# A change to a kernel

A Trainium2 kernel in raw Bass. Each change is traced through the code before it is run; then its result is given, and at the end why.

## The inputs

The reference program's inputs, by name, type and shape:

~~~text
L0_attn_x: float32 [8, 512, 512]
L0_attn_qkv_w: float32 [1536, 512]
L0_attn_qkv_norm_w: float32 [512]
L0_attn_proj_w: float32 [512, 512]
L0_attn_proj_norm_w: float32 [512]
L0_attn_norm_w: float32 [512]
L0_attn_s: float32 [16]
L0_ffn_W1: float32 [2048, 512]
L0_ffn_W2: float32 [512, 2048]
L0_ffn_W3: float32 [2048, 512]
~~~

## The kernel

This version passes the check below. Parts that the changes do not touch are left out, as marked.

~~~python
from contextlib import ExitStack
import numpy as np
import concourse.bass as bass
from concourse import mybir
ALU = mybir.AluOpType
ACT = mybir.ActivationFunctionType
AX = mybir.AxisListType
F32 = mybir.dt.float32
F16 = mybir.dt.float16
I32 = mybir.dt.int32
P = 128
EXPONENT = 0x7F800000
LN_EPS = 1e-5
RMS_EPS = float(np.finfo(np.float32).eps)
OUT_NORM_EPS = 1e-6
TINY = 1e-30
X_SCALE = 2.0 ** 11
W_SCALE = 2.0 ** 15
QKV_SCALE = 2.0 ** 6
SCORE_SCALE = 2.0 ** -20
def macaron_kernel(nc, x, qkv_w, qkv_norm_w, proj_w, proj_norm_w, norm_w, s, w1, w2, w3, out):
    B, T, D = x.shape
    H = w1.shape[0]
    HEADS = s.shape[0]
    HD = D // HEADS
    TT = T // P
    KT = D // P
    HT = H // P
    HG = P // HD
    GROUPS = HEADS // HG
    QKV_T = 3 * D // P
    PROJ_T = D // P
    QK_SCALE = float(HD) ** -0.5
    STAGES = 4
    FOURTHS = 4
    BUTTERFLIES = HT.bit_length() - 1
    assert (D, T, HG, QKV_T, PROJ_T, HT) == (512, 512, 4, 12, 4, 16)
    HID_SCALE = W_SCALE / D
    ctx = ExitStack()
    with ctx:
        def sb(name, shape, dt=F32):
            return ctx.enter_context(nc.sbuf_tensor(name, shape, dt))
        def sem(name):
            return ctx.enter_context(nc.semaphore(name))
# ... lines 45 to 63 left out
        at, offsets, start = {}, {}, 0
# ... lines 65 to 68 left out
        x1 = at["x1"].rearrange("p (t d) -> p t d", t=TT)
        x2 = at["x2"].rearrange("p (t d) -> p t d", t=TT)
# ... lines 71 to 73 left out
        BLOCKS = 3
# ... lines 75 to 81 left out
        parts_dram = nc.dram_tensor("parts_dram", [2, 2, P, 2, T], F16, kind="Internal").ap()
        x1_dram = nc.dram_tensor("x1_dram", [2, P, TT, D], F32, kind="Internal").ap()
        x2_dram = nc.dram_tensor("x2_dram", [2, P, TT, D], F32, kind="Internal").ap()
        res = work[:, offsets["qs"]:offsets["qs"] + TT * D].rearrange("p (t d) -> p t d", t=TT)
        def values(buffer):
            return buffer.rearrange("p t d -> p (t d)").bitcast(F16).rearrange("p (t g a e) -> p t g a e", t=TT, g=GROUPS, a=2)
# ... lines 88 to 98 left out
        w_parts = [hid[:, 0], hid[:, 1]] + [cent[:, b].bitcast(F16).rearrange("p (a d) -> p a d", a=2) for b in (1, 2)]
        keep = ([wqkv[:].rearrange("p k d -> p (k d)")[:, 2 * T * i:2 * T * (i + 1)] for i in range(6)]
                + [wproj[:].rearrange("p k d -> p (k d)")[:, 2 * T * i:2 * T * (i + 1)] for i in range(2)]
                + [at["x1"].bitcast(F16)[:, 2 * T * i:2 * T * (i + 1)] for i in range(4)]
                + [work[:, first + KT * H + T * i:first + KT * H + T * (i + 1)].bitcast(F16) for i in range(2)])
        first_hid = [v.rearrange("p (a t) -> p a t", a=2) for v in keep] + [hid[:, 0], hid[:, 1]]
        ident = sb("ident", [P, P])
        ident16 = sb("ident16", [P, P], F16)
# ... lines 107 to 130 left out
        o_scale = sb("o_scale", [P, 1])
        proj_scale = sb("proj_scale", [P, 1])
        stat = sb("stat", [P, 2 * TT, 6])
        mean = sb("mean", [P, TT])
        ms = sb("ms", [P, 3, 2 * TT])
# ... lines 136 to 138 left out
        def bank(name):
            return ctx.enter_context(nc.psum_tensor(name, [P, 512], F32))
        g_bank, l_bank = bank("g_bank"), bank("l_bank")
        d_bank = [bank(f"d_bank{t}") for t in range(TT)]
        a_bank = [bank("a_bank0"), bank("a_bank1")]
        had_bank = [g_bank, l_bank]
        a_bank16 = [b[:].bitcast(F16).rearrange("p (a k t) -> p a k t", a=2, k=KT) for b in a_bank]
        x_loaded, y_stored = sem("x_loaded"), sem("y_stored")
        g_ready, l_ready, d_ready = sem("g_ready"), sem("l_ready"), sem("d_ready")
        d_step = sem("d_step")
        gate_ready, hfull_ready = sem("gate_ready"), sem("hfull_ready")
        hi_ready, lo_ready = sem("hi_ready"), sem("lo_ready")
        res_done = sem("res_done")
        a_ready = [sem("a_ready0"), sem("a_ready1")]
        a_free = [sem("a_free0"), sem("a_free1")]
        ln_stats, ln_small, ln_veps, ln_rstd = sem("ln_stats"), sem("ln_small"), sem("ln_veps"), sem("ln_rstd")
        ln_cent, ln_norm = sem("ln_cent"), sem("ln_norm")
        ln_hi, ln_lo = sem("ln_hi"), sem("ln_lo")
        flipped = [sem("flipped0"), sem("flipped1")]
        q_hi, q_lo, q_dec = sem("q_hi"), sem("q_lo"), sem("q_dec")
        q_stored, k_stored = sem("q_stored"), sem("k_stored")
        q_moved, k_moved = sem("q_moved"), sem("k_moved")
        x1_stored, x1_back, x2_stored, x2_back = sem("x1_stored"), sem("x1_back"), sem("x2_stored"), sem("x2_back")
        k_hi, k_lo, kd_hi, kd_lo = sem("k_hi"), sem("k_lo"), sem("kd_hi"), sem("kd_lo")
        sc_hi, sc_lo = sem("sc_hi"), sem("sc_lo")
        o_stats, o_scaled, o_small = sem("o_stats"), sem("o_scaled"), sem("o_small")
        state_done = sem("state_done")
        rows_loaded, x_next_loaded = sem("rows_loaded"), sem("x_next_loaded")
        w_loaded = [sem(f"w_loaded{b}") for b in range(STAGES)]
        w2_loaded = [sem(f"w2_loaded{t}") for t in range(KT)]
        qst_loaded = sem("qst_loaded")
        wst_loaded = [sem(f"wst_loaded{q}") for q in range(FOURTHS)]
        pool_const, dve_const, act_const = sem("pool_const"), sem("dve_const"), sem("act_const")
        pool_chain, dve_chain = sem("pool_chain"), sem("dve_chain")
        w_ss, w_sc = sem("w_ss"), sem("w_sc")
        w_hi, w_lo = sem("w_hi"), sem("w_lo")
        w_turned = [sem(f"w_turned{b}") for b in range(4)]
        w2_ss, w2_but, w2_tops, w2_all, w2_f = sem("w2_ss"), sem("w2_but"), sem("w2_tops"), sem("w2_all"), sem("w2_f")
        w2_had, w2_hi, w2_lo = sem("w2_had"), sem("w2_hi"), sem("w2_lo")
        q_sum, q_all, q_scales, q_scaled, q_tern = (sem("q_sum"), sem("q_all"), sem("q_scales"), sem("q_scaled"),
                                                    sem("q_tern"))
        decay_numbers, decay_rates, decay_exp = sem("decay_numbers"), sem("decay_rates"), sem("decay_exp")
        decay_top, decay_fit = sem("decay_top"), sem("decay_fit")
        def feed_forward(i, which, slots, base=0):
            steps = [("begin", i)]
            for j in range(HT):
                steps += [("gate", j)] + slots.get(base + 3 * j, []) + [("lin", j)] + slots.get(base + 3 * j + 1, [])
                if j:
                    steps += [("down", j - 1)]
                steps += [("low", j)] + slots.get(base + 3 * j + 2, [])
            return steps + [("down", HT - 1)] + [("resid", (which, t)) for t in range(TT)]
        def turned_steps(which):
            pre = [("stat", which)] + [("prep", (which, t)) for t in range(3)]
            tr0 = [("turn", (which, 0)), ("prep", (which, 3)), ("turn", (which, 1))]
            tr1 = [("turn", (which, 2)), ("turn", (which, 3))]
            return pre, tr0, tr1
        def norm_steps(which):
            pre = [("stat", which), ("prep", (which, 0))]
            tr0 = [("split", (which, 0)), ("prep", (which, 1)), ("split", (which, 1)), ("prep", (which, 2))]
            tr1 = [("split", (which, 2)), ("prep", (which, 3)), ("split", (which, 3))]
            return pre, tr0, tr1
        def add(slots, at, steps):
            slots.setdefault(at, []).extend(steps)
        def attention_slots(slots, b, period, lead):
            for g in range(GROUPS):
                add(slots, b - lead, [("q", g)])
                add(slots, b - lead + 1, [("qlow", g), ("k", g)])
                add(slots, b - lead + 2, [("klow", g)])
                if g == 0:
                    add(slots, b - 3, [("v", 0), ("v", 1)])
                    add(slots, b - 2, [("v", 2), ("v", 3)])
                add(slots, b - 1, [("kturn", g)])
                add(slots, b, [("score", (g, 0))])
                add(slots, b + 1, [("kv", g), ("score", (g, 1)), ("state", g)])
                for c in range(TT):
                    add(slots, b + 2 + c, [("pv", (g, c))] + ([("score", (g, c + 2))] if c < TT - 2 else []))
                end = b + 2 + TT
                b += period
            add(slots, end + 1, [("ostat", 0), ("ostat", 1)])
            add(slots, end + 2, [("ostat", 2), ("ostat", 3)])
            pre, tr0, tr1 = norm_steps("o")
            add(slots, end + 3, pre)
            add(slots, end + 4, tr0)
            add(slots, end + 5, tr1 + [("fetch", 0)])
            add(slots, end + 7, [("proj", 0), ("proj", 1)])
            add(slots, end + 8, [("proj", 2), ("proj", 3), ("keep", 0)])
            return end + 8
        def norm_slots(slots, at, which, gap=2):
            steps = norm_steps(which)
            for i in range(3):
                add(slots, at + gap * i, steps[i])
        def first_slots():
            slots = {}
            norm_slots(slots, 0, "qkv", 1)
            add(slots, 3, [("early", 0)])
            attention_slots(slots, 8, 8, 4)
            norm_slots(slots, 13, "third")
            return slots
        def middle_slots(last):
            slots = {}
            norm_slots(slots, 0, "ffn2")
            norm_slots(slots, 6, "qkv")
            at = attention_slots(slots, 18, 14, 6)
            add(slots, at - 2, [("back", 0)])
            if last:
                norm_slots(slots, at + 2, "ffn2x")
                norm_slots(slots, at + 8, "qkv7")
            else:
                norm_slots(slots, at + 4, "ffn1")
            return slots
        def last_slots():
            slots = {}
            at = attention_slots(slots, 4, 8, 4)
            add(slots, at - 2, [("back", 0)])
            norm_slots(slots, at + 1, "ffn2", 1)
            assert at + 3 <= 3 * HT - 2
            return slots
        SCALED = [slice(0, 1), slice(1, 2)] + [slice(j, j + 2) for j in range(2, HT, 2)]
        def scaled(j):
            return 1 + next(n for n, js in enumerate(SCALED) if j < js.stop)
        W2_SUMS, Q_SUMS = (0, 1, 3, 4, 6, 7, 9, 10), (4, 8, 11, 14)
        def first_steps():
            pre, tr0, tr1 = turned_steps("ffn1")
            steps = [("begin", 0), ("wsum", 0), ("wscale", 0), pre[0], ("wprep", 0), ("wprep", 1)]
            steps += pre[1:] + [("wsum", 1)] + tr0 + tr1 + [("wscale", 1), ("wprep", 2), ("wprep", 3)]
            steps += [("wsum", 2), ("wsum", 3), ("wscale", 2)]
            flies = [(t, st) for t in range(KT) for st in range(BUTTERFLIES)]
            n_pre, n_tr0, n_tr1 = norm_steps("next")
            for j in range(HT):
                steps += [("gate", j)]
                if j < HT - 2:
                    steps += [("wprep", 2 * j + 4)]
                if j < HT - 4:
                    steps += [("wsum", j + 4)]
                steps += [("lin", j)]
                if j < HT - 2:
                    steps += [("wprep", 2 * j + 5)]
                if j < HT - 4 and j % 2:
                    steps += [("wscale", (j + 5) // 2)]
                if j in W2_SUMS:
# ... lines 279 to 301 left out
            for j in range(HT):
                steps += [("down", j)] + slots.get(j, [])
            return steps + [("resid", ("ffn1", t)) for t in range(TT)]
        FIRST = first_steps()
        WITH_FIRST_ATTENTION = feed_forward(0, "ffn1", first_slots())
        MIDDLE = feed_forward(0, "ffn1", middle_slots(False)) + feed_forward(1, "ffn2", middle_slots(False), 3 * HT)
        LAST_MIDDLE = feed_forward(0, "ffn1", middle_slots(True)) + feed_forward(1, "ffn2", middle_slots(True), 3 * HT)
        WITH_LAST_ATTENTION = feed_forward(0, "ffn2", last_slots())
        LAST = feed_forward(0, "ffn2", {10: [("back", 0)]})
        def bank_use(step, arg):
            if step == "turn":
                return arg[1] % 2, 2
            if step == "v":
                return arg % 2, 2
            if step == "proj":
                return arg % 2, 1
            if step in ("w2turn", "qturn"):
                return arg % 2, 1
            if step == "pv":
                return (1, 1) if arg[1] == 0 else None
            return {"q": (0, 1), "k": (0, 1), "score": (0, 1), "kturn": (1, 1), "kv": (1, 1)}.get(step)
        def count_uses(steps):
            fills, copies, uses, before = [0, 0], [0, 0], {}, {}
            for step, arg in steps:
                before[step, arg] = tuple(copies)
                use = bank_use(step, arg)
                if use:
                    uses[step, arg] = (use[0], fills[use[0]])
                    fills[use[0]] += 1
                    copies[use[0]] += use[1]
                elif step == "pv":
                    uses[step, arg] = uses["pv", (arg[0], 0)]
            return uses, before, tuple(fills), tuple(copies)
        USES = {id(x): count_uses(x)
                for x in (FIRST, WITH_FIRST_ATTENTION, MIDDLE, LAST_MIDDLE, WITH_LAST_ATTENTION, LAST)}
        class FeedForward:
            def __init__(self, n, which, batch, x):
                self.n, self.which, self.batch, self.x, self.source = n, which, batch, x, None
        class Place:
            def __init__(self, steps, fills, copies, norms, ffns, attn=0):
                self.steps, self.ffns, self.attn, self.fills, self.copies = steps, ffns, attn, fills, copies
                self.uses, self.before, self.all_fills, self.all_copies = USES[id(steps)]
# ... lines 344 to 356 left out
            def filled(self, step, arg):
                b, n = self.uses[step, arg]
                return b, self.fills[b] + (n + 1)
            def copied(self, step, arg, b):
                return self.copies[b] + self.before[step, arg][b]
            def after(self):
                return ([a + n for a, n in zip(self.fills, self.all_fills)],
                        [a + n for a, n in zip(self.copies, self.all_copies)])
        def known_zero(v):
            return isinstance(v, int) and v <= 0
        PLAN = [(FIRST, 0, (("ffn1", 0, xt),)), (WITH_FIRST_ATTENTION, 0, (("ffn1", 1, xt),))]
# ... lines 368 to 370 left out
        def program(eng, run):
            counts, n = ([0, 0], [0, 0]), 0
            norms = dict.fromkeys(("all", "ln", "ffn1", "qkv", "o", "ffn2"), 0)
            for steps, attn, ffns in PLAN:
                ffns = [FeedForward(n + i, *f) for i, f in enumerate(ffns)]
                n += len(ffns)
                place = Place(steps, *counts, norms, ffns, attn)
                run(place)
                counts = place.after()
        def norm_source(which):
            return {"ffn1": xin, "next": x_next, "third": x1, "qkv": x1, "qkv7": x1}.get(which, x2)
        def norm_target(steps, which):
            return {"ffn2": xt, "ffn2x": yt, "third": yt, "qkv": zt, "qkv7": zt, "o": zt}.get(which, xt if steps is FIRST else yt)
        def flips(m, t):
            return 16 * (2 * (m - 1) + t // 2 + 1)
        def hidden(place, j):
            return first_hid[j] if place.steps is FIRST else hid[:, j % 2]
        block = ctx.enter_context(nc.Block())
        @block.sync
        def _(sp):
            def load_chunk(j):
                for m, mat in enumerate((w1, w3)):
                    sp.dma_start(stage[:, j % STAGES, m, :], mat[P * j:P * (j + 1), :]).then_inc(w_loaded[j % STAGES], 16)
            def quarter(q):
                src = qkv_w[q * D:(q + 1) * D, :] if q < 3 else proj_w
                return src.rearrange("(c p) d -> p c d", p=P)
            def load_half(q, half):
                rows_h = slice(2 * half, 2 * half + 2)
                sp.dma_start(qst[:, rows_h, :], quarter(q)[:, rows_h, :]).then_inc(qst_loaded, 16)
            def load_w2(t, half):
                cols = slice(half * H // 2, (half + 1) * H // 2)
                sp.dma_start(w2n[:, t, cols], w2[P * t:P * (t + 1), cols]).then_inc(w2_loaded[t], 16)
# ... lines 403 to 410 left out
            for c in range(HT):
# ... lines 412 to 420 left out
                if c in q_loads:
                    q, half = q_loads[c]
                    if q and half == 0:
                        sp.wait_ge(q_sum, q)
                    load_half(q, half)
                if c == 12:
                    sp.dma_start(x_next, x[1].rearrange("(t p) d -> p t d", p=P)).then_inc(x_next_loaded, 16)
                if c == HT - 1:
                    for dst, src in ((qnw_row, qkv_norm_w), (nw_row, norm_w), (pw_row, proj_norm_w), (s_row, s)):
                        sp.dma_start(dst[:], src.rearrange("(a n) -> a n", a=1).partition_broadcast(P)).then_inc(rows_loaded, 16)
            sp.wait_ge(w2_had, HT)
            for q in range(FOURTHS):
                sp.dma_start(wst[:, 4 * q:4 * q + 4, :], quarter(q)).then_inc(wst_loaded[q], 16)
            x_tiles = x.rearrange("b (t p) d -> (b t) p d", p=P)
            out_tiles = out.rearrange("b (t p) d -> (b t) p d", p=P)
            def run(place):
                for step, arg in place.steps:
                    if step == "begin":
                        f = place.ffns[arg]
                    elif step == "resid" and arg == ("ffn1", TT - 1):
                        sp.wait_ge(res_done, TT * (f.n + 1))
                        if f.batch >= 2:
                            sp.wait_ge(x1_back, 16 * (f.batch - 1))
                        sp.dma_start(x1_dram[f.batch % 2], x1).then_inc(x1_stored, 16)
                        if f.batch < B - 1:
                            sp.dma_start(xin[:], x_tiles[bass.ds((f.batch + 1) * TT, TT)].rearrange("t p d -> p t d")
                                         ).then_inc(x_loaded, 16)
                    elif step == "resid" and place.steps is LAST:
                        t = arg[1]
                        sp.wait_ge(res_done, TT * f.n + t + 1)
                        sp.dma_start(out_tiles[f.batch * TT + t], res[:, t, :]).then_inc(y_stored, 16)
                    elif step == "resid" and arg == ("ffn2", TT - 1):
                        sp.wait_ge(res_done, TT * (f.n + 1))
                        sp.dma_start(out_tiles[bass.ds(f.batch * TT, TT)].rearrange("t p d -> p t d"), res).then_inc(y_stored, 16)
                    elif step == "early":
                        sp.wait_ge(ln_norm, TT * (place.norm["qkv"] + 1))
                        sp.wait_ge(x1_stored, 16)
                        sp.dma_start(x1, x[2].rearrange("(t p) d -> p t d", p=P)).then_inc(x_next_loaded, 16)
                    elif step == "fetch":
                        sp.wait_ge(ln_norm, TT * (place.norm["o"] + 1))
                        sp.wait_ge(x1_stored, 16 * (place.attn + 1))
                        sp.dma_start(x2, x1_dram[place.attn % 2]).then_inc(x1_back, 16)
                    elif step == "keep":
                        for t in (TT - 2, TT - 1):
                            b, _ = place.filled("proj", t)
                            sp.wait_ge(a_free[b], place.copied("proj", t, b) + 1)
                        if place.attn >= 2:
                            sp.wait_ge(x2_back, 16 * (place.attn - 1))
                        sp.dma_start(x2_dram[place.attn % 2], x2).then_inc(x2_stored, 16)
                    elif step == "back":
                        if place.steps is not LAST:
                            b, fill = place.filled("score", (GROUPS - 1, TT - 1))
                            sp.wait_ge(a_ready[b], fill)
                        batch = place.ffns[-1].batch
                        if batch:
                            sp.wait_ge(y_stored, 16 * batch)
                        sp.wait_ge(x2_stored, 16 * (batch + 1))
                        sp.dma_start(res, x2_dram[batch % 2]).then_inc(x2_back, 16)
                    elif step == "qlow":
                        ag = place.attn * GROUPS + arg
                        sp.wait_ge(q_lo, ag + 1)
                        if ag >= 2:
                            sp.wait_ge(q_moved, 16 * BLOCKS * (ag - 1))
                        sp.dma_start(parts_dram[ag % 2, 0], q_parts[:]).then_inc(q_stored, 16)
                    elif step == "klow":
                        g = arg
                        ag = place.attn * GROUPS + g
                        sp.wait_ge(k_lo, ag + 1)
                        if ag >= 2:
                            sp.wait_ge(k_moved, 16 * BLOCKS * (ag - 1))
                        sp.dma_start(parts_dram[ag % 2, 1], k_parts[:]).then_inc(k_stored, 16)
                        if g:
                            b, fill = place.filled("score", (g - 1, TT - 1))
                            sp.wait_ge(a_ready[b], fill)
                        elif place.attn >= 2:
                            sp.wait_ge(y_stored, 16 * (place.attn - 1))
                        sp.wait_ge(q_stored, 16 * (ag + 1))
                        for i, part in enumerate((0, 1, 0)):
                            sp.dma_start(qs[HD * i:HD * (i + 1)],
                                         parts_dram[ag % 2, 0, :, part].rearrange("(h p) t -> p h t", h=HG)).then_inc(q_moved, 16)
                        sp.wait_ge(k_stored, 16 * (ag + 1))
                        for i, part in enumerate((0, 0, 1)):
                            sp.dma_start(ks[HD * i:HD * (i + 1)],
                                         parts_dram[ag % 2, 1, :, part].rearrange("(h p) t -> p h t", h=HG)).then_inc(k_moved, 16)
                    elif step == "split":
                        which, t = arg
                        m = place.norm[which]
                        sp.wait_ge(ln_lo, TT * (m - 1) + (t + 1))
                        sp.dma_start_transpose(norm_target(place.steps, which)[:, :, :, P * t:P * (t + 1)].rearrange("p a k t -> p (a k) t"),
                                               halves[:, t % 2].rearrange("p a d -> p (a d)")).then_inc(flipped[t % 2], 16)
            program(sp, run)
            sp.wait_ge(y_stored, 16 * (B - 1 + TT))
        @block.gpsimd
        def _(pool):
            chain = [0]
            def link(ins):
                chain[0] += 1
                ins.then_inc(pool_chain, 1)
                pool.wait_ge(pool_chain, chain[0])
            link(nc.gpsimd.memset(ident[:], 0.0))
            nc.gpsimd.affine_select(out=ident[:], in_=ident[:], pattern=[[-1, P]], compare_op=ALU.not_equal, fill=1.0,
                                    base=0, channel_multiplier=1).then_inc(pool_const, 1)
            nc.gpsimd.memset(half[:], -0.5).then_inc(pool_const, 1)
            nc.gpsimd.iota(junk[:, 2 * P:3 * P].bitcast(I32), [[0, P]], base=0, channel_multiplier=1).then_inc(pool_const, 1)
            nc.gpsimd.iota(junk[:, 3 * P:4 * P].bitcast(I32), [[1, P]], base=0, channel_multiplier=0).then_inc(pool_const, 1)
            pool.wait_ge(pool_const, 4)
            def run(place):
                for step, arg in place.steps:
                    if step == "stat":
                        m = place.norm[arg]
                        pool.wait_ge(ln_veps, m + 1)
                        if not known_zero(m):
                            pool.wait_ge(ln_norm, TT * m)
                        nc.gpsimd.tensor_tensor(rstd[:], veps[:], half[:], ALU.pow).then_inc(ln_rstd, 1)
                    elif step == "q":
                        ag = place.attn * GROUPS + arg
                        if arg:
                            b, fill = place.filled("pv", (arg - 1, 0))
# ... lines 539 to 543 left out
                    elif step == "fly":
                        t, st = arg
                        src, dst = (w2n[:, t, :], w2p) if st % 2 == 0 else (w2p, w2n[:, t, :])
                        if st == 0:
                            pool.wait_ge(w2_loaded[t], 32)
# ... lines 549 to 556 left out
                        if st < BUTTERFLIES - 1:
                            link(ins)
                        else:
                            ins.then_inc(w2_but, 1)
                    elif step == "wtop":
# ... lines 562 to 580 left out
        def _(act):
# ... lines 582 to 585 left out
            def sum_squares(v, out, done):
                act.wait_ge(*squares[-1])
                nc.scalar.activation(junk[:], v, ACT.Square, accum_out=out).then_inc(done, 1)
                squares.append((done, 1 + sum(1 for d, _ in squares if d is done)))
            def run(place):
                for step, arg in place.steps:
# ... lines 592 to 624 left out
                    elif step == "decay":
                        act.wait_ge(decay_rates, 3)
                        act.wait_ge(ln_norm, 2 * TT)
                        for h in range(HEADS):
                            ins = nc.scalar.activation(mask[:, h, :], junk[:, 0:P], ACT.Exp, scale=s_row[:, h:h + 1])
# ... lines 630 to 664 left out
                    elif step == "prep" and not (place.steps is FIRST and arg[0] == "ffn1"):
                        which, t = arg
                        m = place.norm[which]
                        act.wait_ge(ln_norm, TT * m + (t + 1))
                        if not known_zero(flips(m, t) - 16):
                            act.wait_ge(flipped[t % 2], flips(m, t) - 16)
# ... lines 671 to 706 left out
                    elif step == "v":
# ... lines 708 to 710 left out
                        if t == 0 and place.attn:
                            act.wait_ge(x2_stored, 16 * place.attn)
                            act.wait_ge(ln_norm, TT * (place.ffn2 + 1))
                        nc.scalar.mul(values(x2)[:, t, :, 0, :],
                                      a_bank[b][:].rearrange("p (g e) -> p g e", g=GROUPS), QKV_SCALE / X_SCALE).then_inc(a_free[b], 1)
# ... lines 716 to 733 left out
        def _(dve):
            chain = [0]
            def link(ins):
                chain[0] += 1
                ins.then_inc(dve_chain, 1)
                dve.wait_ge(dve_chain, chain[0])
            def power(out, in_, flip):
                if flip:
                    return nc.vector.tensor_scalar(out.bitcast(I32), in_.bitcast(I32), EXPONENT, EXPONENT,
                                                   ALU.bitwise_and, ALU.bitwise_xor)
                return nc.vector.tensor_scalar(out.bitcast(I32), in_.bitcast(I32), EXPONENT, None, ALU.bitwise_and)
            def inverse_norm(out, ss):
                link(nc.vector.tensor_scalar(out.bitcast(I32), ss.bitcast(I32), 24, None, ALU.logical_shift_right))
                return nc.vector.tensor_scalar(out.bitcast(I32), out.bitcast(I32), -float(1 << 23), float(189 << 23),
                                               ALU.mult, ALU.add)
# ... lines 749 to 761 left out
            def run(place):
                a = place.attn
                for step, arg in place.steps:
# ... lines 765 to 838 left out
                    elif step == "qprep":
# ... lines 840 to 842 left out
                        else:
                            dve.wait_ge(flipped[0], flips(place.norm["next"], 2))
                        for r in (2 * arg, 2 * arg + 1):
                            dve.wait_ge(q_scaled, r + 1)
# ... lines 847 to 863 left out
                    elif step == "resid":
# ... lines 865 to 867 left out
                        if t == 0:
                            if which == "ffn1":
                                dve.wait_ge(x_loaded, 16 * (f.batch + 1))
                                if f.batch:
                                    dve.wait_ge(x1_stored, 16 * f.batch)
                            else:
                                dve.wait_ge(x2_back, 16 * (f.batch + 1))
                        nc.vector.scalar_tensor_tensor(out=dst[:, t, :], in0=d_bank[t][:], scalar=ffn_unscale[:],
                                                       in1=src[:, t, :], op0=ALU.mult, op1=ALU.add).then_inc(res_done, 1)
                    elif step == "stat" and arg != "o":
                        m, m_ln = place.norm[arg], place.stats[arg]
                        src = norm_source(arg)
                        if arg == "ffn1":
                            dve.wait_ge(x_loaded, 16 * (0 if place.steps is FIRST else place.attn + 2) + 16)
                        elif arg in ("next", "third"):
                            dve.wait_ge(x_next_loaded, 16 if arg == "next" else 32)
                        elif arg in ("qkv", "qkv7"):
                            dve.wait_ge(res_done, TT * n)
# ... lines 886 to 888 left out
                        for t in range(TT):
                            nc.vector.bn_stats(stat[:, t, :], src[:, t, :]).then_inc(ln_stats, 1)
                        dve.wait_ge(ln_stats, TT * (m_ln + 1))
                        even, odd = stat[:, 0:TT, 1], stat[:, 0:TT, 4]
                        nc.vector.tensor_tensor(mean[:], even, odd, ALU.add).then_inc(ln_small, 1)
                        nc.vector.tensor_tensor(ms[:, 0, 0:TT], even, odd, ALU.subtract).then_inc(ln_small, 1)
                        nc.vector.tensor_tensor(ms[:, 1, 0:TT], stat[:, 0:TT, 2], stat[:, 0:TT, 5], ALU.add).then_inc(ln_small, 1)
                        base = 5 * m_ln
                        dve.wait_ge(ln_small, base + 2)
# ... lines 898 to 908 left out
                    elif step == "ostat":
                        t = arg
                        src = x2
                        dve.wait_ge(a_free[1], place.copied(step, arg, 1))
                        nc.vector.bn_stats(stat[:, t, :], src[:, t, :]).then_inc(o_stats, 1)
                        nc.vector.tensor_tensor(src[:, t, :], src[:, t, :], nw_row[:], ALU.mult).then_inc(o_scaled, 1)
                        dve.wait_ge(o_scaled, TT * a + (t + 1))
                        nc.vector.bn_stats(stat[:, TT + t, :], src[:, t, :]).then_inc(o_stats, 1)
                    elif step == "stat":
                        m = place.norm[arg]
# ... lines 919 to 922 left out
                        nc.vector.tensor_tensor(ms[:, 1, :], odd, odd, ALU.mult).then_inc(o_small, 1)
                        nc.vector.tensor_tensor(ms[:, 2, :], stat[:, :, 2], stat[:, :, 5], ALU.add).then_inc(o_small, 1)
                        dve.wait_ge(o_small, base + 2)
                        nc.vector.tensor_tensor(ms[:, 0, :], ms[:, 0, :], ms[:, 1, :], ALU.add).then_inc(o_small, 1)
# ... lines 927 to 936 left out
                    elif step == "prep":
# ... lines 938 to 947 left out
                        if which in ("qkv", "qkv7"):
                            nc.vector.scalar_tensor_tensor(out=to, in0=src, scalar=mean[:, t:t + 1], in1=qnw_row[:],
                                                           op0=ALU.subtract, op1=ALU.mult).then_inc(ln_cent, 1)
                            dve.wait_ge(ln_cent, TT * (B - 1 if which == "qkv7" else a) + (t + 1))
                            ins = nc.vector.tensor_scalar(to, to, rstd[:, t:t + 1], None, ALU.mult)
                        elif which == "o":
                            ins = nc.vector.scalar_tensor_tensor(out=to, in0=src, scalar=rstd[:, t:t + 1],
                                                                 in1=pw_row[:], op0=ALU.mult, op1=ALU.mult)
                        else:
                            ins = nc.vector.tensor_scalar(to, src, mean[:, t:t + 1], rstd[:, t:t + 1],
                                                          ALU.subtract, ALU.mult)
                        ins.then_inc(ln_norm, 1)
                    elif step == "turn":
                        which, t = arg
# ... lines 962 to 991 left out
                    elif step == "v":
# ... lines 993 to 995 left out
                        dve.wait_ge(a_free[b], place.copied(step, arg, b) + 1)
                        v = values(x2)[:, t]
                        nc.vector.scalar_tensor_tensor(out=v[:, :, 1, :], in0=a_bank[b][:].rearrange("p (g e) -> p g e", g=GROUPS),
                                                       scalar=QKV_SCALE / X_SCALE, in1=v[:, :, 0, :], op0=ALU.mult,
# ... lines 1000 to 1028 left out
                    elif step == "kv":
                        g = arg
                        b, fill = place.filled(step, arg)
                        dve.wait_ge(a_ready[b], fill)
                        nc.vector.tensor_tensor(state, a_bank[b][:, 0:(TT - 1) * P].rearrange("p (c e) -> p c e", c=TT - 1),
                                                diag[:].rearrange("p (a e) -> p a e", a=1).to_broadcast([P, TT - 1, P]),
                                                ALU.mult).then_inc(a_free[b], 1)
                    elif step == "state":
                        g = arg
                        ag = a * GROUPS + g
                        b, _ = place.filled("kv", g)
                        dve.wait_ge(a_free[b], place.copied("kv", g, b) + 1)
                        for c in range(1, TT - 1):
                            if c > 1:
                                dve.wait_ge(state_done, (TT - 2) * ag + (c - 1))
                            nc.vector.scalar_tensor_tensor(out=state[:, c, :], in0=state[:, c - 1, :], scalar=lam_T[:, g:g + 1],
                                                           in1=state[:, c, :], op0=ALU.mult, op1=ALU.add).then_inc(state_done, 1)
                    elif step == "proj":
                        t = arg
                        b, fill = place.filled(step, arg)
                        dve.wait_ge(a_ready[b], fill)
                        dve.wait_ge(x1_back, 16 * (a + 1))
                        nc.vector.scalar_tensor_tensor(out=x2[:, t, :], in0=a_bank[b][:],
                                                       scalar=proj_scale[:], in1=x2[:, t, :], op0=ALU.mult,
                                                       op1=ALU.add).then_inc(a_free[b], 1)
            program(dve, run)
        @block.tensor
        def _(pe):
            pe.wait_ge(pool_const, 1)
            pe.wait_ge(act_const, 1)
            def take(place, step, arg):
                b, _ = place.uses[step, arg]
                free = place.copied(step, arg, b)
                if not known_zero(free):
                    pe.wait_ge(a_free[b], free)
                return b
            def landed(place, step, arg, b):
                free = place.copied(step, arg, b)
                if not known_zero(free):
                    pe.wait_ge(a_free[b], free)
            def run(place):
                for step, arg in place.steps:
                    if step == "begin":
                        f = place.ffns[arg]
                        n = f.n
# ... lines 1074 to 1080 left out
                    elif step == "w2had":
# ... lines 1082 to 1085 left out
                        if j >= 2:
                            pe.wait_ge(w2_lo, j - 1)
                        else:
                            pe.wait_ge((gate_ready, hfull_ready)[j], HT)
                        nc.tensor.matmul(had_bank[j % 2][:], hadamard[:], w2c[j % 2], start=True, stop=True).then_inc(w2_had, 1)
                    elif step in ("gate", "lin"):
                        j = arg
                        src = f.x
                        wt, dst, done = (w1t, g_bank, g_ready) if step == "gate" else (w3t, l_bank, l_ready)
                        if step == "gate" and j == 0:
                            if place.steps is FIRST:
                                for b in range(2):
                                    landed(place, step, arg, b)
                            else:
                                for t in (2, 3):
                                    pe.wait_ge(flipped[t % 2], flips(f.source, t))
                        if place.steps is FIRST:
                            tile = 2 * j + (step == "lin")
                            pe.wait_ge(w_turned[tile % 4], 16 * (tile // 4 + 1))
                        if not known_zero(n * HT + j):
                            pe.wait_ge(gate_ready if step == "gate" else hfull_ready, n * HT + j)
                        for k in range(KT):
                            for wp, xp in ((0, 0), (0, 1), (1, 0)):
                                ins = nc.tensor.matmul(dst[:], wt[:, wp, k, P * j:P * (j + 1)], src[:, xp, k, :],
                                                       start=(k == 0 and wp == xp), stop=(k == KT - 1 and wp == 1))
                        ins.then_inc(done, 1)
                    elif step == "down":
# ... lines 1113 to 1127 left out
                    elif step == "turn":
                        which, t = arg
                        m = place.norm[which]
                        b = take(place, step, arg)
                        pe.wait_ge(ln_norm, TT * m + (t + 1))
                        for k in range(KT):
                            ins = nc.tensor.transpose(a_bank[b][:, P * k:P * (k + 1)], cent[:, t % 3, P * k:P * (k + 1)], ident[:])
# ... lines 1135 to 1151 left out
                    elif step in ("q", "k"):
                        g = arg
                        b = take(place, step, arg)
                        if step == "q" and g == 0:
                            for t in (2, 3):
                                pe.wait_ge(flipped[t % 2], flips(place.qkv, t))
                        src = zt
                        col = "qk".index(step) * D + P * g
# ... lines 1160 to 1170 left out
                    elif step == "score":
                        g, c = arg
                        b = take(place, step, arg)
                        if c == 0:
                            pe.wait_ge(q_moved, 16 * BLOCKS * (place.attn * GROUPS + (g + 1)))
                            pe.wait_ge(k_moved, 16 * BLOCKS * (place.attn * GROUPS + (g + 1)))
                        for h in range(HG):
                            ins = nc.tensor.matmul(a_bank[b][:, P * h:P * (h + 1)], ks[0:BLOCKS * HD, h, P * c:P * (c + 1)],
                                                   qs[0:BLOCKS * HD, h, P * c:P * (c + 1)], start=True, stop=True)
                        ins.then_inc(a_ready[b], 1)
                    elif step == "kv":
                        g = arg
                        b = take(place, step, arg)
                        pe.wait_ge(kd_lo, place.attn * GROUPS + (g + 1))
                        if g == 0:
                            pe.wait_ge(a_free[1 - b], place.copied("v", TT - 2, 1 - b) + 2)
# ... lines 1187 to 1192 left out
                    elif step == "pv":
                        g, c = arg
                        b = place.uses[step, arg][0]
                        if c == 0:
                            take(place, step, arg)
                        pe.wait_ge(sc_lo, TT * (place.attn * GROUPS + g) + (c + 1))
                        if c:
                            if c == 1:
                                pe.wait_ge(q_dec, place.attn * GROUPS + (g + 1))
                            if c >= 2:
                                pe.wait_ge(state_done, (TT - 2) * (place.attn * GROUPS + g) + (c - 1))
                            nc.tensor.matmul(a_bank[b][:, P * c:P * (c + 1)], qdec[:, P * c:P * (c + 1)], state[:, c - 1, :],
                                             start=False, stop=False, skip_group_check=True)
# ... lines 1206 to 1214 left out
                    elif step == "proj":
                        t = arg
                        b = take(place, step, arg)
                        pe.wait_ge(flipped[t % 2], flips(place.norm["o"], t))
                        src = zt
                        for k in range(KT):
# ... lines 1221 to 1225 left out
_INS = ["L0_attn_x", "L0_attn_qkv_w", "L0_attn_qkv_norm_w", "L0_attn_proj_w", "L0_attn_proj_norm_w", "L0_attn_norm_w",
        "L0_attn_s", "L0_ffn_W1", "L0_ffn_W2", "L0_ffn_W3"]
def kernel(**inputs):
# ... lines 1229 to 1234 left out
    for name in _INS:
        a = _np.ascontiguousarray(inputs[name])
        arrays[f"in_{name}_dram"] = a
        args.append(nc.dram_tensor(f"in_{name}_dram", a.shape, _mybir.dt.from_np(a.dtype), kind="ExternalInput").ap())
    args.append(nc.dram_tensor("out_0_dram", inputs["L0_attn_x"].shape, _mybir.dt.float32, kind="ExternalOutput").ap())
# ... lines 1240 to 1242 left out
~~~

## The check

Each version is built for the chip and then run in the instruction-level simulator with its race detector on. The run must end, and the outputs must be finite and agree with the reference within bounds. A version can fail by a data race, a semaphore race, a deadlock, NaN or inf, wrong values, a read of memory that it has not written, or a refusal by the build. The simulator fills memory that was never written with NaN and refuses most reads of bytes that still belong to an earlier tile.

## Change 1, to the kernel above

~~~diff
--- before.py
+++ after.py
@@ -216,42 +216,52 @@
                 b += period
             add(slots, end + 1, [("ostat", 0), ("ostat", 1)])
             add(slots, end + 2, [("ostat", 2), ("ostat", 3)])
-            pre, tr0, tr1 = norm_steps("o")
-            add(slots, end + 3, pre)
-            add(slots, end + 4, tr0)
-            add(slots, end + 5, tr1 + [("fetch", 0)])
-            add(slots, end + 7, [("proj", 0), ("proj", 1)])
-            add(slots, end + 8, [("proj", 2), ("proj", 3), ("keep", 0)])
-            return end + 8
-        def norm_slots(slots, at, which, gap=2):
-            steps = norm_steps(which)
-            for i in range(3):
-                add(slots, at + gap * i, steps[i])
+            return end + 3
+        def norm_slots(slots, at, which):
+            add(slots, at, [("stat", which)])
+            add(slots, at + 1, [("prep", (which, 0))])
+            for t in range(1, TT):
+                add(slots, at + t + 1, [("split", (which, t - 1)), ("prep", (which, t))])
+            add(slots, at + TT + 1, [("split", (which, TT - 1))])
+            return at + TT + 2
+        def packed_norm_slots(slots, at, which):
+            for i, steps in enumerate(norm_steps(which)):
+                add(slots, at + i, steps)
+            return at + 3
         def first_slots():
             slots = {}
-            norm_slots(slots, 0, "qkv", 1)
+            packed_norm_slots(slots, 0, "qkv")
             add(slots, 3, [("early", 0)])
-            attention_slots(slots, 8, 8, 4)
-            norm_slots(slots, 13, "third")
+            at = attention_slots(slots, 8, 8, 4)
+            norm_slots(slots, 19, "third")
+            at = packed_norm_slots(slots, at, "o")
+            add(slots, at + 1, [("proj", 0), ("proj", 1)])
+            add(slots, at + 2, [("proj", 2), ("proj", 3), ("keep", 0)])
             return slots
         def middle_slots(last):
             slots = {}
-            norm_slots(slots, 0, "ffn2")
-            norm_slots(slots, 6, "qkv")
-            at = attention_slots(slots, 18, 14, 6)
-            add(slots, at - 2, [("back", 0)])
+            at = norm_slots(slots, 0, "ffn2")
+            at = norm_slots(slots, at, "qkv")
+            at = attention_slots(slots, at + 8, 11, 6)
+            add(slots, at, [("back", 0)])
+            at = norm_slots(slots, at, "o")
+            for t in range(TT):
+                add(slots, at + 2 + t, [("proj", t)])
+            add(slots, at + 2 + TT, [("keep", 0)])
+            at = norm_slots(slots, at + 3 + TT, "ffn2x" if last else "ffn1")
             if last:
-                norm_slots(slots, at + 2, "ffn2x")
-                norm_slots(slots, at + 8, "qkv7")
-            else:
-                norm_slots(slots, at + 4, "ffn1")
+                at = norm_slots(slots, at, "qkv7")
+            assert at + 4 <= 6 * HT
             return slots
         def last_slots():
             slots = {}
             at = attention_slots(slots, 4, 8, 4)
-            add(slots, at - 2, [("back", 0)])
-            norm_slots(slots, at + 1, "ffn2", 1)
-            assert at + 3 <= 3 * HT - 2
+            add(slots, at, [("back", 0)])
+            at = packed_norm_slots(slots, at, "o")
+            add(slots, at + 1, [("proj", 0), ("proj", 1)])
+            add(slots, at + 2, [("proj", 2), ("proj", 3), ("keep", 0)])
+            at = packed_norm_slots(slots, at + 3, "ffn2")
+            assert at + 1 <= 3 * HT
             return slots
         SCALED = [slice(0, 1), slice(1, 2)] + [slice(j, j + 2) for j in range(2, HT, 2)]
         def scaled(j):
@@ -440,7 +450,7 @@
                     elif step == "resid" and arg == ("ffn1", TT - 1):
                         sp.wait_ge(res_done, TT * (f.n + 1))
                         if f.batch >= 2:
-                            sp.wait_ge(x1_back, 16 * (f.batch - 1))
+                            sp.wait_ge(x1_back, 16 * TT * (f.batch - 1))
                         sp.dma_start(x1_dram[f.batch % 2], x1).then_inc(x1_stored, 16)
                         if f.batch < B - 1:
                             sp.dma_start(xin[:], x_tiles[bass.ds((f.batch + 1) * TT, TT)].rearrange("t p d -> p t d")
@@ -456,10 +466,6 @@
                         sp.wait_ge(ln_norm, TT * (place.norm["qkv"] + 1))
                         sp.wait_ge(x1_stored, 16)
                         sp.dma_start(x1, x[2].rearrange("(t p) d -> p t d", p=P)).then_inc(x_next_loaded, 16)
-                    elif step == "fetch":
-                        sp.wait_ge(ln_norm, TT * (place.norm["o"] + 1))
-                        sp.wait_ge(x1_stored, 16 * (place.attn + 1))
-                        sp.dma_start(x2, x1_dram[place.attn % 2]).then_inc(x1_back, 16)
                     elif step == "keep":
                         for t in (TT - 2, TT - 1):
                             b, _ = place.filled("proj", t)
@@ -508,6 +514,10 @@
                         sp.wait_ge(ln_lo, TT * (m - 1) + (t + 1))
                         sp.dma_start_transpose(norm_target(place.steps, which)[:, :, :, P * t:P * (t + 1)].rearrange("p a k t -> p (a k) t"),
                                                halves[:, t % 2].rearrange("p a d -> p (a d)")).then_inc(flipped[t % 2], 16)
+                        if which == "o" and place.steps is not WITH_LAST_ATTENTION:
+                            if t == 0:
+                                sp.wait_ge(x1_stored, 16 * (place.attn + 1))
+                            sp.dma_start(x2[:, t, :], x1_dram[place.attn % 2, :, t, :]).then_inc(x1_back, 16)
             program(sp, run)
             sp.wait_ge(y_stored, 16 * (B - 1 + TT))
         @block.gpsimd
@@ -1047,9 +1057,11 @@
                         t = arg
                         b, fill = place.filled(step, arg)
                         dve.wait_ge(a_ready[b], fill)
-                        dve.wait_ge(x1_back, 16 * (a + 1))
+                        added = x1 if place.steps is WITH_LAST_ATTENTION else x2
+                        if added is x2:
+                            dve.wait_ge(x1_back, 16 * (TT * a + t + 1))
                         nc.vector.scalar_tensor_tensor(out=x2[:, t, :], in0=a_bank[b][:],
-                                                       scalar=proj_scale[:], in1=x2[:, t, :], op0=ALU.mult,
+                                                       scalar=proj_scale[:], in1=added[:, t, :], op0=ALU.mult,
                                                        op1=ALU.add).then_inc(a_free[b], 1)
             program(dve, run)
         @block.tensor
~~~

### Trace

1. The hunks, in diff order.
   - `attention_slots` drops the "o" norm, `fetch`, `proj` and `keep`, and returns `end + 3`.
   - `norm_slots` spreads to six slots; `packed_norm_slots` is new.
   - `first_slots`, `middle_slots` and `last_slots` place "o", `proj` and `keep` themselves, and `middle_slots` and `last_slots` also `back`. The period in the middle is 11 instead of 14.
   - In `resid`, the `x1_back` wait becomes `16 * TT * (f.batch - 1)`.
   - SP's `fetch` is removed. `split` of "o" now issues one load of `x2[:, t, :]` per tile, each adding 16 to `x1_back`.
   - DVE's `proj` waits `16 * (TT * a + t + 1)`, or adds `x1` in WITH_LAST_ATTENTION.

2. Do all slots exist? In `middle_slots`, ffn2 returns 6 and qkv returns 12, so attention starts with b = 20. Groups sit at b = 20, 31, 42, 53, end = 59, and the return is 62. The "o" norm takes slots 62 to 67 and returns 68; proj takes 70 to 73 and keep 74. The next norm starts at 75 and returns 81; qkv7 returns 87. The assert reads 91 <= 96. In `last_slots`, b = 4, 12, 20, 28, end = 34, return 37; "o" takes 37 to 39, proj 41 and 42, ffn2 43 to 45; the assert reads 47 <= 48. `first_slots` has b = 8 to 32 and return 41, with keep at 46. Every slot is emitted.

3. Does period 11 break the group order? Group g has scores at b, b+1, b+2, b+3 and pv at b+2 to b+5. The next q is at b+5, appended after pv(g,3); the next klow is at b+7, where SP waits for score (g,3), queued at b+3. The next kturn is at b+10. Bank counts come from `count_uses` over the new lists, so they follow the move. No cycle arises in this order.

4. Does `back` moved ahead of `stat o` overwrite live data? It loads `res`, 2048 floats from the offset of `qs`. It still waits for `score` (3,3) through `a_ready`, and all four scores of group 3 are emitted by slot end-3. It also waits `y_stored` at 16*batch and `x2_stored` at 16*(batch+1). For MIDDLE with attn 1 and ffn2 batch 0, that is 16, from the keep of attention 0 in the earlier place. In WITH_LAST_ATTENTION batch B-2 needs 16*(B-1), the keep of attention B-2. Both are earlier on SP, so there is no hang. The allocation lines after `qs` are left out.

5. Is `x2[:, t, :]` free when its new load is issued? The load follows `sp.wait_ge(ln_lo, TT * (m - 1) + (t + 1))`. The "o" prep of tile t reads `x2[:, t]` on DVE before it adds to `ln_norm`; ACT waits for that before making the halves whose low part yields `ln_lo`. The statistics of all four tiles precede prep 0. The load touches tile t only, so prep of t+1 may still read its own slice. That write-after-read is ordered.

6. Is the DRAM source ready and protected? At t = 0 SP waits `x1_stored` at 16*(attn+1), and later tiles follow in SP's program order. For the reuse of a DRAM half, batch 2 waits 16*4*1 = 64, the four loads of attention 0; batch 3 waits 128. The `resid` of ffn1 comes at slot 48 while the loads of that place begin at 63, so no later load can have been issued to fill that count. This wait is sound.

7. Does `added = x1` read batch B-1's residual? `resid` of ffn1 in LAST_MIDDLE writes x1 for the last batch and qkv7 reads it as such. In WITH_LAST_ATTENTION the printed steps contain no `early` and no ffn1 `resid`, so no printed line writes `x1` there. DVE writes and reads are separated by a whole place with `res_done` waited before qkv-type statistics. The read is legal: one PSUM input, one SBUF input, a pointer scalar.

8. Do the new `x1_back` waits identify their own load? Take attention 0. SP issues load 0 after transpose 0, load 1 after transpose 1, then loads 2 and 3, each `.then_inc(x1_back, 16)`. DVE waits 16 for proj 0, 32 for proj 1, 48 for proj 2 and 64 for proj 3. Before the change one load per attention made the wait of 16 unambiguous.

9. Could something finish load 0 before load 1 is issued? Between them SP waits `ln_lo` = TT*(m-1)+2 only. That count comes from ACT and DVE making the halves of tile 1; prep waits for `flipped[t % 2]`, which counts transposes, not x2 loads. No wait on `x1_back` stands on SP between the loads. So several of these loads can be in flight together.

10. Could the PE wait for proj close it? PE waits `flipped[t % 2]` at `flips(norm["o"], t)`. Transpose 0 was issued before load 0, and transposes 1, 2 and 3 precede their own loads. A transpose's completion proves nothing about its own load, which is issued after it, and the Trainium skill's DMA page ("DMA: Bandwidth & Descriptors") says completion is not FIFO per issuing engine. With 128 partitions on 16 engines, load 1 may have 12 increments landed while load 2 has given 4; `x1_back` reads 32 and DVE reads `x2[:, 1]` with parts unwritten. The same page warns that two DMAs in flight on one semaphore let a wait for 16·(k+1) pass early and asks for one semaphore per in-flight slot.

11. Middle trip, attention 1: DVE waits 80, 96, 112, 128. The value 64 is certain, since proj 3 of attention 0 waited for it, but 96 can be made of increments of load 0 and any of loads 1 to 3. Only 128 requires all. The spread of slots 63 to 70 makes early completion likely but orders nothing. In `first_slots` the packed norm puts all splits in 42 and 43 with proj at 42, then the gap is even shorter.

12. Correcting the slots in step 11: `first_slots` returns 41 from attention, so the packed norm uses 41, 42, 43 and returns 44; proj 0 and 1 are at 45. The splits 2 and 3 at slot 43 still have no completion wait before proj 0.

13. How do the neighbouring counts compare? The flipped pair alternates by tile, and prep waits for the earlier use of the same one; `q_moved` and `k_moved` are waited at full groups of 48. Those printed waits cover complete sets, whereas proj 0 to 2 wait for a prefix of a set in flight.

14. Weighing: slot placement, bank counts, `back`, DRAM reuse and the x1 read close on printed lines. The fault is the prefix waits on `x1_back` at proj 1 and 2, first met in attention 0. It exists on every schedule, because loads 1 to 3 of an attention are not ordered with each other. It should be reported as a semaphore wait that different increments can meet; the data race on x2 is its consequence, and wrong values are less likely to come first. The residual doubt is how strictly the detector treats loads from one queue.

Verdict before the run: it fails with a semaphore race (chance of passing: 14 in 100).

### Result

The version failed with a semaphore race.

~~~text
SemaphoreRace: DVE (I-5439) waits for semaphore $133 x1_back >= 32, which can be met by SP (I-269) (incremented it to 32) and also by SP (I-272) (incremented it to 48): on hardware the wait may pass after either.
~~~

## Trying a fix

Steps 8, 10 and 14 found it: 32 is the wait of proj 1 in attention 0, 16 * (TT * 0 + 1 + 1), while SP I-269 and I-272 raise `x1_back` to 32 and 48. Each tile slot needs its own semaphore, which keeps the per-tile arrival.

~~~diff
--- before.py
+++ after.py
@@ -159,5 +159,6 @@
         q_stored, k_stored = sem("q_stored"), sem("k_stored")
         q_moved, k_moved = sem("q_moved"), sem("k_moved")
-        x1_stored, x1_back, x2_stored, x2_back = sem("x1_stored"), sem("x1_back"), sem("x2_stored"), sem("x2_back")
+        x1_stored, x2_stored, x2_back = sem("x1_stored"), sem("x2_stored"), sem("x2_back")
+        x1_back = [sem(f"x1_back{t}") for t in range(TT)]
         k_hi, k_lo, kd_hi, kd_lo = sem("k_hi"), sem("k_lo"), sem("kd_hi"), sem("kd_lo")
         sc_hi, sc_lo = sem("sc_hi"), sem("sc_lo")
@@ -451,5 +452,6 @@
                         sp.wait_ge(res_done, TT * (f.n + 1))
                         if f.batch >= 2:
-                            sp.wait_ge(x1_back, 16 * TT * (f.batch - 1))
+                            for t in range(TT):
+                                sp.wait_ge(x1_back[t], 16 * (f.batch - 1))
                         sp.dma_start(x1_dram[f.batch % 2], x1).then_inc(x1_stored, 16)
                         if f.batch < B - 1:
@@ -518,5 +520,5 @@
                             if t == 0:
                                 sp.wait_ge(x1_stored, 16 * (place.attn + 1))
-                            sp.dma_start(x2[:, t, :], x1_dram[place.attn % 2, :, t, :]).then_inc(x1_back, 16)
+                            sp.dma_start(x2[:, t, :], x1_dram[place.attn % 2, :, t, :]).then_inc(x1_back[t], 16)
             program(sp, run)
             sp.wait_ge(y_stored, 16 * (B - 1 + TT))
@@ -1060,5 +1062,5 @@
                         added = x1 if place.steps is WITH_LAST_ATTENTION else x2
                         if added is x2:
-                            dve.wait_ge(x1_back, 16 * (TT * a + t + 1))
+                            dve.wait_ge(x1_back[t], 16 * (a + 1))
                         nc.vector.scalar_tensor_tensor(out=x2[:, t, :], in0=a_bank[b][:],
                                                        scalar=proj_scale[:], in1=added[:, t, :], op0=ALU.mult,
~~~

Each `x1_back[t]` has one load per attention. The next load of tile t follows the "o" prep of the next attention, hence DVE's earlier wait, so no uncounted increment can meet it. SP's reuse waits precede later loads in its own order. Three more semaphores should fit. The main risk is a second fault among the moved slots, or a left-out line that uses `x1_back`; neither is indicated by the printed lines. Chance of passing: 80 in 100.

The patched version passed the check.

The pass confirms that one semaphore per tile removes the reported race; no run on a chip was made. It cures the fault and gives up no overlap: `proj` still waits per tile, at the cost of three more semaphores. "Each `x1_back[t]` has one load per attention" is too wide: WITH_LAST_ATTENTION issues none and adds `x1`. The waits in `resid` were patched too, and no run tested that hunk alone.

## Why change 1 failed

The rule that decides it: the Trainium skill's page "DMA: Bandwidth & Descriptors" says that completion is not FIFO per issuing engine, and that two DMAs in flight on one semaphore can satisfy a wait early. The original kernel was safe because `fetch` issued one load per attention, and the next one waits for the next "o" `prep`, which DVE reaches only after its `proj` waits on the earlier load. By that page a chip could add stale `x2` bytes; not run.

The trace in hindsight. The verdict before the run was right, by the right cause. Steps 8 to 10 decided it.

Step 6 says "the loads of that place begin at 63"; `norm_slots` from 62 puts `prep` 0 at 63 and the first `split` at 64. Step 11 repeats it in "slots 63 to 70": the loads are in 64 to 67 and `proj` starts at 70. Step 11 also has "with proj at 42" for `first_slots`; it is 45, as step 12 corrects. Step 7 says "separated by a whole place"; the ffn1 `resid` that writes `x1` stands in the middle of LAST_MIDDLE and `proj` reads it in slots 41 and 42 of the next place, so less than that lies between. The read still follows the write in DVE's order, with the `res_done` wait of `stat` "qkv7" between them.

The message settles the detector doubt of step 14 for loads on one queue. It names only the wait for 32, so the fault in the wait of 48 stays derived from code. Steps 4 and 7 touch the left-out allocation and `PLAN`; the pass of the patched version shows no fault there in the simulator.

To carry over. When a change splits one DMA into several on the same semaphore and consumers wait for intermediate counts, check whether each load has completed before the next is issued. If none has, and the consumer knows none of them complete through another wait, only the count for the whole set identifies any of them; one semaphore per load keeps the finer waits.
